# A change to a kernel

A Trainium2 kernel in raw Bass. Each change is traced through the code before it is run; then its result is given, and at the end why.

## The inputs

From the reference program:

~~~python
kernel_name = 'mk_dlrm_tower_d1_rec_r8_2fca9b'
~~~

The reference program's inputs, by name, type and shape:

~~~text
dense_ctx: float32 [512, 16]
ids: int32 [512, 32]
tbl_0: float32 [12500, 256]
tbl_1: float32 [1000, 256]
tbl_2: float32 [1000, 256]
tbl_3: float32 [1250, 256]
tbl_4: float32 [12500, 256]
tbl_5: float32 [12500, 256]
tbl_6: float32 [12500, 256]
tbl_7: float32 [1000, 256]
tbl_8: float32 [12500, 256]
tbl_9: float32 [1000, 256]
tbl_10: float32 [1250, 256]
tbl_11: float32 [1250, 256]
tbl_12: float32 [1000, 256]
tbl_13: float32 [1250, 256]
tbl_14: float32 [1000, 256]
tbl_15: float32 [1000, 256]
tbl_16: float32 [12500, 256]
tbl_17: float32 [1250, 256]
tbl_18: float32 [12500, 256]
tbl_19: float32 [1250, 256]
tbl_20: float32 [12500, 256]
tbl_21: float32 [1250, 256]
tbl_22: float32 [1250, 256]
tbl_23: float32 [1000, 256]
tbl_24: float32 [1000, 256]
tbl_25: float32 [1250, 256]
tbl_26: float32 [1250, 256]
tbl_27: float32 [1250, 256]
tbl_28: float32 [1250, 256]
tbl_29: float32 [1250, 256]
tbl_30: float32 [1000, 256]
tbl_31: float32 [1000, 256]
W_top1: float32 [512, 512]
b_top1: float32 [512]
W_top2: float32 [512, 256]
b_top2: float32 [256]
W_top3: float32 [256, 1]
~~~

## The kernel

This version passes the check below. Parts that the changes do not touch are left out, as marked.

~~~python
from contextlib import ExitStack
import concourse.bass as bass
from concourse import mybir
F32 = mybir.dt.float32
I32 = mybir.dt.int32
U8 = mybir.dt.uint8
ALU = mybir.AluOpType
ACT = mybir.ActivationFunctionType
P = 128
FIELDS = 32
QUADS = P // FIELDS
BATCH = 512
DIM = 256
CHUNKS = DIM // P
GROUPS = BATCH // QUADS
SLOTS = FIELDS // QUADS
H1 = 512
H2 = 256
N1 = H1 // P
N2 = H2 // P
DENSE = 16
ROW_BYTES = DIM * 4
BLOCK = 128
BLOCKS = BATCH // BLOCK
BLOCK_GROUPS = BLOCK // QUADS
HOTS = (0, 4, 4, 2)
HOT = max(HOTS)
HOT_CHUNKS = 8
HOT_BATCH = BATCH - BLOCK
UNIT = tuple((l, b) for b in range(BLOCKS - 1) for l in range(HOT - HOTS[b + 1], HOT))
UNITS = len(UNIT)
UNIT_STEPS = HOT_CHUNKS * CHUNKS
MASKS = 3
COLD = tuple(FIELDS - hot for hot in HOTS)
OWN = tuple(QUADS * cold for cold in COLD)
BLOCK_FETCHES = tuple(BLOCK_GROUPS - hot for hot in HOTS)
FIRST_FETCH = tuple(sum(BLOCK_FETCHES[:b]) for b in range(BLOCKS))
FETCHES = sum(BLOCK_FETCHES)
PAIRS = FETCHES // 2
RING = 24
PARTS = tuple((BLOCK_GROUPS * b + first, BLOCK_GROUPS * b + end) for b in range(BLOCKS)
# ... lines 42 to 44 left out
SET = 32
SETS = BLOCK // SET
FIRST_SET = len(PARTS) - SETS
HALF = FIELDS // 2
FOURS = HALF // QUADS
PACKED = FOURS + 1
ALONE = ((3, 15, 0), (2, 11, 60))
MOVED = ((1, 7, 20, 0), (0, 3, 24, 1))
DENSE_ALONE = 104
MOVES = len(ALONE) + len(MOVED)
SINGLE = (43, 83, 109)
SP_ROWS = 320
ACT_ROWS = P * len(SINGLE) - SP_ROWS
ACT_ROW_PAIRS = range(10, 42)
LOAD = 32
GATHERED = tuple(n for n in range(FETCHES) if n not in SINGLE)
FIRST_IDLE_PASSES = (26, 36)
SET_AT = {52: 0, 55: 1}
SUM_AT = {56: 0}
def block_of(fetch):
    return max(b for b in range(BLOCKS) if fetch >= FIRST_FETCH[b])
def group_of(fetch):
    b = block_of(fetch)
    return BLOCK_GROUPS * b + fetch - FIRST_FETCH[b]
def groups_by(pair):
    fetch = 2 * pair + 2
    return group_of(fetch) if fetch < FETCHES else GROUPS
def last_pair(b):
    return (FIRST_FETCH[b] + BLOCK_FETCHES[b]) // 2 - 1
# ... lines 74 to 88 left out
DOTS_AT = dots_by_pair()
MOVE_AT = {**{20 + n: ((0, n),) for n in range(MOVES)}, **{34 + n: ((1, n),) for n in range(MOVES)},
# ... lines 91 to 111 left out
MLP_AT = mlp_stages()
def lookups_by_pair():
    at = {}
    pair = 1
    for unit in range(UNITS):
        first = 0
# ... lines 118 to 122 left out
LOOKUP_AT = lookups_by_pair()
UNIT_END = {unit: pair for pair, (unit, _, end) in LOOKUP_AT.items() if end == UNIT_STEPS}
FIRST_USE = {l: min(n for n, (table, _) in enumerate(UNIT) if table == l) for l, _ in UNIT}
UNIT_START = {unit: pair for pair, (unit, first, _) in LOOKUP_AT.items() if first == 0}
LOAD_AT = {1: ("table", 1, 0), 2: ("table", 1, 1), 4: ("table", 2, 0), 5: ("table", 2, 1), 6: ("ids", 1),
           7: ("table", 3, 0), 8: ("table", 3, 1), 9: ("ids", 2),
           **{10 + n: ("w1_packed", n) for n in range(PACKED)}, 16: ("w2",),
           **{24 + n: ("w1", n) for n in range(SLOTS)}}
def tower_kernel(nc, ids, single_ids, hot_ids, hot_tables, tables, dense, w1, w1_packed, w2, vectors, y):
    with ExitStack() as ctx:
        def sb(name, shape, dt=F32):
            return ctx.enter_context(nc.sbuf_tensor(name, shape, dt))
        def psum(name, shape):
            return ctx.enter_context(nc.psum_tensor(name, shape, F32))
        def sem(name):
            return ctx.enter_context(nc.semaphore(name))
        ids_sb = sb("ids_sb", [P, 2, FETCHES], I32)
        idx = sb("idx", [P, FETCHES], I32)
        ident = sb("ident", [P, P])
# ... lines 142 to 155 left out
        w1_sb = sb("w1_sb", [P, SLOTS, H1])
        w1_packed_sb = sb("w1_packed_sb", [P, PACKED, H1])
        w2_sb = sb("w2_sb", [P, N1, H2])
        vec_sb = sb("vec_sb", [P, N1 + 2 * N2])
        h1 = sb("h1", [P, N1, BLOCK])
        sums = sb("sums", [P, SETS, H1])
        adder = sb("adder", [P, SET])
        h2 = sb("h2", [P, N2, BLOCK])
        y_row = sb("y_row", [1, BATCH])
        single_u8 = single_rows[:].bitcast(U8)
        tables_u8 = tables.rearrange("r d -> (r d)").bitcast(U8)
        b1 = vec_sb[:, 0:N1]
        b2 = vec_sb[:, N1:N1 + N2]
        w3 = vec_sb[:, N1 + N2:N1 + 2 * N2]
        xt_ps = psum("xt_ps", [P, 2, CHUNKS, 2, P])
        gram_ps = psum("gram_ps", [P, 3, 16, FIELDS])
        hot_ps = psum("hot_ps", [P, 4, BLOCK])
        act_ps = psum("act_ps", [P, 4, BLOCK])
        dve_ps = psum("dve_ps", [P, 4, BLOCK])
        h1_ps = [act_ps[:, 0, :], dve_ps[:, 0, :], act_ps[:, 1, :], dve_ps[:, 1, :]]
        h2_ps = [act_ps[:, 2, :], dve_ps[:, 2, :]]
        y_ps = dve_ps[0:1, 3, :]
        hot_bank = hot_ps[:].rearrange("p a b -> p (a b)")
        last_ps = [xt_ps[:, PAIRS % 2, 0, 0, :], hot_ps[:, 0, :]]
        last_shared_ps = [xt_ps[:, PAIRS % 2, 0:1, 0:1, OWN[-1]:P], hot_ps[:, 0:1, OWN[-1]:P].unsqueeze(1)]
        last_banks = [gram_ps[:, n].rearrange("p a b -> p (a b)")[:, 0:H1 // 2]
                      for n in ((len(PARTS) - 2) % 3, (len(PARTS) - 3) % 3)]
        ids_loaded = sem("ids_loaded")
        single_loaded = sem("single_loaded")
        hot_ids_loaded = [sem(f"hot_ids_loaded_{n}") for n in range(BLOCKS - 1)]
        hot_loaded = [[sem(f"hot_loaded_{l}_{n}") for n in range(2)] for l in range(HOT)]
# ... lines 187 to 189 left out
        z_zeroed = sem("z_zeroed")
# ... lines 191 to 203 left out
        hot_copied = sem("hot_copied")
# ... lines 205 to 211 left out
        hot_placed_last = sem("hot_placed_last")
        gram_done = sem("gram_done")
        adder_ready = sem("adder_ready")
        set_done = sem("set_done")
        set_copied = sem("set_copied")
        last_set_done = sem("last_set_done")
        last_set_act = sem("last_set_act")
        last_set_dve = sem("last_set_dve")
        z_dve = sem("z_dve")
        z_act = sem("z_act")
        h1_done = sem("h1_done")
        h1_act = sem("h1_act")
        h1_dve = sem("h1_dve")
        h2_done = sem("h2_done")
        h2_act = sem("h2_act")
        h2_dve = sem("h2_dve")
        y_done = sem("y_done")
        y_copied = sem("y_copied")
        y_stored = sem("y_stored")
        z_by_quad = z[:].rearrange("p s (g q) -> p q g s", q=QUADS)
        def copy_dots(copy, quads, part, piece):
            first, end = PARTS[part]
            for q, jq in [(q, jq) for q in quads for jq in range(QUADS)][piece[0]:piece[1]]:
# ... lines 235 to 246 left out
        def copy_own(copy, pair, places):
            bank = pair % 2
            if block_of(2 * pair) == 0:
                return copy(xt[:, bank, :, places].rearrange("p k l q f -> p (k l q f)"),
                            xt_ps[:, bank, :, places].rearrange("p k l r -> p (k l r)"))
            b = block_of(2 * pair)
            return copy(xt[:, bank, :, places].rearrange("p k l q f -> p (k l) q f")[:, :, :, 0:COLD[b]],
                        xt_ps[:, bank, :, places, 0:OWN[b]].rearrange("p k l (q f) -> p (k l) q f", q=QUADS))
        def copy_shared(copy, fetch, ps, chunks, count):
            b = block_of(fetch)
            field = fetch - FIRST_FETCH[b]
            to = last_xt[:, b - 1, chunks, 0:HOTS[b]].rearrange("p k g q f -> p k (g q) f")
            return copy(to[:, :, :, field:field + count].rearrange("p k s f -> p k f s"), ps)
        def place_hot(copy, pair):
            s = QUADS * group_of(2 * pair) - BLOCK
            b = block_of(2 * pair)
            return copy(xt[:, pair % 2].rearrange("p k l q f -> p k (l q) f")[:, :, :, COLD[b]:FIELDS],
                        hot_xt[:, :, s:s + 2 * QUADS, HOT - HOTS[b]:HOT])
        def place_hot_last(copy, b):
            s = BLOCK * b - QUADS * HOTS[b]
            return copy(last_xt[:, b - 1, :, 0:HOTS[b]].rearrange("p k g q f -> p k (g q) f")[:, :, :, COLD[b]:FIELDS],
                        hot_xt[:, :, s:s + QUADS * HOTS[b], HOT - HOTS[b]:HOT])
        def fetch_rows(engine, kind, lo, hi):
            _, starts = nc.values_load_multi_w_load_instructions(
                row_at[:, lo:hi], engines=[kind], min_val=0, max_val=(tables.shape[0] - 1) * ROW_BYTES,
                skip_runtime_bounds_check_because="each DMA checks its own address against the table's end")
            for n, start in enumerate(starts):
                at, p = divmod(lo + n, P)
                yield engine.dma_start(single_u8[p:p + 1, at, :], tables_u8[bass.ds(start, ROW_BYTES)]
                                       ).then_inc(single_landed[at], 16)
        block = ctx.enter_context(nc.Block())
        @block.sync
        def _(sp):
            sp.dma_start(ids_sb[:], ids).then_inc(ids_loaded, 16)
            sp.dma_start(single_sb[:], single_ids).then_inc(single_loaded, 16)
            sp.wait_ge(row_at_ready, 1)
            for lo in range(0, SP_ROWS, LOAD):
                for _ in fetch_rows(sp, mybir.EngineType.SP, lo, min(lo + LOAD, SP_ROWS)):
                    pass
            sp.wait_ge(y_copied, BLOCKS)
            sp.dma_start(y.rearrange("b o -> o b"), y_row[:]).then_inc(y_stored, 16)
            sp.wait_ge(y_stored, 16)
        @block.gpsimd
        def _(pool):
            nc.gpsimd.iota(hot_number_i[:], pattern=[[1, HOT_CHUNKS]], base=0,
                           channel_multiplier=HOT_CHUNKS).then_inc(numbered, 1)
            nc.gpsimd.memset(ident[:], 0.0).then_inc(ident_zeroed, 1)
            pool.wait_ge(ident_zeroed, 1)
            nc.gpsimd.affine_select(out=ident[:], in_=ident[:], compare_op=ALU.not_equal, fill=1.0,
                                    base=0, pattern=[[-1, P]], channel_multiplier=1).then_inc(ident_ready, 1)
            pool.wait_ge(idx_ready, 1)
            for n, fetch in enumerate(GATHERED):
                if n == RING:
                    pool.wait_ge(idx_ready, 2)
                if n >= RING:
                    pool.wait_ge(transposed, GATHERED[n - RING] + 1)
                pool.indirect_dma_start(rows[:, n % RING, :], None, tables,
                                        bass.IndirectOffsetOnAxis(idx[:, fetch:fetch + 1], 0)
                                        ).then_inc(rows_landed[n % RING], 16)
        @block.tensor
        def _(pe):
            def fetched(fetch):
                if fetch in SINGLE:
                    n = SINGLE.index(fetch)
                    pe.wait_ge(single_landed[n], 16 * P)
                    return single_rows[:, n, :]
                n = GATHERED.index(fetch)
                pe.wait_ge(rows_landed[n % RING], 16 * (n // RING + 1))
                return rows[:, n % RING, :]
            def transpose_fetch(fetch):
                x = fetched(fetch)
                for k in range(CHUNKS):
                    last = nc.tensor.transpose(xt_ps[:, fetch // 2 % 2, k, fetch % 2, :], x[:, P * k:P * (k + 1)],
                                               ident[:])
                last.then_inc(transposed, 1)
# ... lines 322 to 333 left out
            def gram_fetch(fetch):
                gram_group(group_of(fetch), xt[:, fetch // 2 % 2, :, fetch % 2])
            def gram_last(b):
                pe.wait_ge(hot_placed_last, b)
                for n in range(HOTS[b]):
                    gram_group(BLOCK_GROUPS * (b + 1) - HOTS[b] + n, last_xt[:, b - 1, :, n])
            def wait_placed(pair):
                if block_of(2 * pair) > 0:
                    pe.wait_ge(hot_placed, pair - last_pair(0))
            def gram_pair(pair):
                pe.wait_ge(xt_ready, pair + 1)
                wait_placed(pair)
                for place in range(2):
                    gram_fetch(2 * pair + place)
                b = block_of(2 * pair)
                if b and pair == last_pair(b):
                    gram_last(b)
            def look_up(unit, first, end):
                l, b = UNIT[unit]
                for step in range(first, end):
                    k, c = divmod(step, HOT_CHUNKS)
                    if step == 0:
                        pe.wait_ge(mask_ready, unit + 1)
                        if unit:
                            pe.wait_ge(hot_copied, unit)
                    if unit == FIRST_USE[l] and k == 0 and c % (HOT_CHUNKS // 2) == 0:
                        pe.wait_ge(hot_loaded[l][2 * c // HOT_CHUNKS], 16)
                    last = nc.tensor.matmul(hot_ps[:, k, :], hot_sb[:, l, c, P * k:P * (k + 1)],
                                            mask[:, unit % MASKS, c, :],
                                            start=(c == 0), stop=(c == HOT_CHUNKS - 1))
                if end == UNIT_STEPS:
                    last.then_inc(looked_up, 1)
            def idle(passes):
                for _ in range(passes):
                    nc.tensor.transpose(hot_ps[:, 0, :], ident[:], ident[:])
            def h1_part(b, m, n, count):
                if n == 0:
                    if m == 0 and b:
                        pe.wait_ge(h2_act, b)
                    elif m == 1 and b:
                        pe.wait_ge(y_copied, b)
                    elif m >= 2:
                        pe.wait_ge(h1_dve if m % 2 else h1_act, 2 * b + 1)
                if n == 0 and m == 0:
                    parts = sum(end <= BLOCK_GROUPS * (b + 1) for _, end in PARTS)
# ... lines 379 to 389 left out
                                            start=(s == 0), stop=(s == PACKED - 1))
                if n == count - 1:
                    last.then_inc(h1_done, 1)
            def multiply_set(n, ps, features):
                if n == 0:
                    pe.wait_ge(dense_loaded, 16)
                    pe.wait_ge(w1_loaded, 16 * SLOTS)
                pe.wait_ge(z_dve, FIRST_SET + n + 1)
                pe.wait_ge(z_act, FIRST_SET + n + 1)
                first = BLOCK * (BLOCKS - 1) + SET * n
                for s in range(SLOTS):
                    q = s % QUADS
                    last = nc.tensor.matmul(ps[SET * q:SET * (q + 1), :], z[:, s, first:first + SET],
                                            w1_sb[:, s, features], start=(s < QUADS), stop=(s >= QUADS))
                return last
            def first_sets(n):
                if n:
                    pe.wait_ge(set_copied, n)
                multiply_set(n, hot_bank, slice(0, H1)).then_inc(set_done, 1)
            def add_set(n, m):
                return nc.tensor.matmul(h1_ps[m][:, SET * n:SET * (n + 1)], sums[:, n, P * m:P * (m + 1)], adder[:])
            def add_first_set(n):
                pe.wait_ge(h2_act, BLOCKS - 1)
                pe.wait_ge(y_copied, BLOCKS - 1)
                pe.wait_ge(adder_ready, 1)
                pe.wait_ge(set_copied, n + 1)
                for m in range(N1):
                    add_set(n, m)
            def h2_part(b, m):
                if b == 0:
                    pe.wait_ge(w2_loaded, 16)
                pe.wait_ge(h1_act, 2 * b + 2)
                for k in (0, 2, 1, 3):
                    if m == 0 and k % 2:
                        pe.wait_ge(h1_dve, 2 * b + k // 2 + 1)
                    last = nc.tensor.matmul(h2_ps[m], w2_sb[:, k, P * m:P * (m + 1)],
                                            h1[:, k, :], start=(k == 0), stop=(k == N1 - 1))
                last.then_inc(h2_done, 1)
            def y_all(b):
                if b == 0:
                    pe.wait_ge(vec_loaded, 16)
                pe.wait_ge(h2_dve, b + 1)
                for m in reversed(range(N2)):
                    if m == 0:
                        pe.wait_ge(h2_act, b + 1)
                    last = nc.tensor.matmul(y_ps, w3[:, m:m + 1], h2[:, m, :],
                                            start=(m == N2 - 1), stop=(m == 0))
                last.then_inc(y_done, 1)
            def mlp_at(pair):
                for kind, *what in MLP_AT.get(pair, ()):
                    if kind == "h1":
                        h1_part(*what)
                    elif kind == "h2":
                        h2_part(*what)
                    else:
                        y_all(*what)
# ... lines 446 to 450 left out
            for pair in range(1, PAIRS - 1):
# ... lines 452 to 454 left out
                if pair in LOOKUP_AT:
                    look_up(*LOOKUP_AT[pair])
                mlp_at(pair)
                if pair in SET_AT:
                    first_sets(SET_AT[pair])
                if pair in SUM_AT:
                    add_first_set(SUM_AT[pair])
            gram_pair(PAIRS - 2)
            transpose_fetch(FETCHES - 2)
            x = fetched(FETCHES - 1)
            pe.wait_ge(set_copied, 2)
            for k in range(CHUNKS):
                last = nc.tensor.transpose(last_ps[k], x[:, P * k:P * (k + 1)], ident[:])
            last.then_inc(transposed, 1)
            add_first_set(1)
            pe.wait_ge(xt_ready, PAIRS)
            wait_placed(PAIRS - 1)
            gram_fetch(FETCHES - 2)
            pe.wait_ge(xt_last_dve, 1)
            pe.wait_ge(xt_last_act, 1)
            gram_fetch(FETCHES - 1)
            gram_last(BLOCKS - 1)
            first_sets(SETS - 2)
            for n, ps in enumerate(last_banks):
                multiply_set(SETS - 1, ps, slice(H1 // 2 * n, H1 // 2 * (n + 1))).then_inc(last_set_done, 1)
            add_first_set(SETS - 2)
            pe.wait_ge(last_set_dve, 1)
            add_set(SETS - 1, 0)
            pe.wait_ge(last_set_act, 1)
            add_set(SETS - 1, 2).then_inc(h1_done, 2)
            add_set(SETS - 1, 1)
            add_set(SETS - 1, 3).then_inc(h1_done, 2)
            b = BLOCKS - 1
            for m in range(N2):
                h2_part(b, m)
            y_all(b)
        def last_own(copy, k):
            return copy(xt[:, (PAIRS - 1) % 2, k, 1, :, 0:COLD[-1]],
                        last_ps[k][:, 0:OWN[-1]].rearrange("p (q f) -> p q f", q=QUADS))
        def last_shared(copy, k):
            return copy_shared(copy, FETCHES - 1, last_shared_ps[k], slice(k, k + 1), 1)
        @block.vector
        def _(dve):
            dve.wait_ge(ids_loaded, 16)
            for lo, hi in ((0, RING + 1), (RING + 1, FETCHES)):
                nc.vector.tensor_tensor(idx[:, lo:hi], ids_sb[:, 0, lo:hi], ids_sb[:, 1, lo:hi],
                                        ALU.add).then_inc(idx_ready, 1)
            dve.wait_ge(single_loaded, 16)
            nc.vector.tensor_tensor(row_at[:], single_sb[:, 0, :], single_sb[:, 1, :],
                                    ALU.add).then_inc(row_summed, 1)
            dve.wait_ge(row_summed, 1)
            nc.vector.tensor_scalar(row_at[:], row_at[:], ROW_BYTES, None, ALU.mult).then_inc(row_at_ready, 1)
            nc.vector.memset(z_alone[:], 0.0).then_inc(z_zeroed, 1)
            dve.wait_ge(numbered, 1)
            nc.vector.tensor_copy(hot_number[:], hot_number_i[:]).then_inc(number_ready, 1)
            def make_mask(unit):
                l, b = UNIT[unit]
                if unit == 0:
                    dve.wait_ge(number_ready, 1)
                if unit == 0 or b != UNIT[unit - 1][1]:
                    dve.wait_ge(hot_ids_loaded[b], 16)
                if unit >= MASKS:
                    dve.wait_ge(looked_up, unit - MASKS + 1)
                for c in range(HOT_CHUNKS):
                    last = nc.vector.tensor_scalar(mask[:, unit % MASKS, c, :],
                                                   hot_ids_sb[:, b, l, :],
                                                   hot_number[:, c:c + 1], None, ALU.is_equal)
                last.then_inc(mask_ready, 1)
            def copy_pair(pair):
                dve.wait_ge(transposed, 2 * pair + 2)
                if block_of(2 * pair):
                    copy_shared(nc.vector.tensor_copy, 2 * pair, xt_ps[:, pair % 2, :, :, OWN[block_of(2 * pair)]:P],
                                slice(0, CHUNKS), 2)
                copy_own(nc.vector.tensor_copy, pair, slice(0, 2)).then_inc(xt_ready, 1)
            def dots(part, piece):
                dve.wait_ge(gram_done, PARTS[part][1])
                last = copy_dots(nc.vector.tensor_copy, (0, 1), part, piece)
                if piece[1] == 8:
                    last.then_inc(z_dve, 1)
            def h1_relu(b, m):
                dve.wait_ge(h1_done, N1 * b + m + 1)
                nc.vector.tensor_scalar(h1[:, m, :], h1_ps[m], b1[:, m:m + 1], 0.0,
                                        ALU.add, ALU.max).then_inc(h1_dve, 1)
            def h2_relu(b):
                dve.wait_ge(h2_done, N2 * b + 2)
                nc.vector.tensor_scalar(h2[:, 1, :], h2_ps[1], b2[:, 1:2], 0.0,
                                        ALU.add, ALU.max).then_inc(h2_dve, 1)
            def y_copy(b):
                dve.wait_ge(y_done, b + 1)
                nc.vector.tensor_copy(y_row[:, BLOCK * b:BLOCK * (b + 1)], y_ps).then_inc(y_copied, 1)
            def mlp_behind(pair):
                for kind, b, *what in MLP_AT.get(pair - 1, ()):
                    if kind == "h1" and what[0] % 2 and what[1] == what[2] - 1:
                        h1_relu(b, what[0])
                    elif kind == "h2" and what[0] == 1:
                        h2_relu(b)
                    elif kind == "y":
                        y_copy(b)
            for pair in range(PAIRS - 1):
                if pair == 2:
                    dve.wait_ge(vec_loaded, 16)
                mlp_behind(pair)
                copy_pair(pair)
# ... lines 558 to 565 left out
                if pair == UNIT_END[UNITS - 1]:
                    dve.wait_ge(ident_ready, 1)
                    for q in range(QUADS):
                        here = slice(SET * q, SET * (q + 1))
                        last = nc.vector.tensor_copy(adder[here, :], ident[here, here])
                    last.then_inc(adder_ready, 1)
            part = len(PARTS) - 1
            dve.wait_ge(transposed, FETCHES - 1)
            copy_shared(nc.vector.tensor_copy, FETCHES - 2, xt_ps[:, (PAIRS - 1) % 2, :, 0:1, OWN[-1]:P],
                        slice(0, CHUNKS), 1)
            copy_own(nc.vector.tensor_copy, PAIRS - 1, slice(0, 1)).then_inc(xt_ready, 1)
            dve.wait_ge(transposed, FETCHES)
            last_own(nc.vector.tensor_copy, 0)
            last_shared(nc.vector.tensor_copy, 0).then_inc(xt_last_dve, 1)
            dots(part, (0, 8))
            dve.wait_ge(last_set_done, 1)
            nc.vector.tensor_copy(sums[:, SETS - 1, 0:H1 // 2], last_banks[0]).then_inc(last_set_dve, 1)
            b = BLOCKS - 1
            dve.wait_ge(h1_done, N1 * BLOCKS)
            h1_relu(b, 1)
            h1_relu(b, 3)
            h2_relu(b)
            y_copy(b)
        @block.scalar
        def _(act):
            hot_by_row = hot_tables.rearrange("l (p c) d -> l p c d", c=HOT_CHUNKS)
            def load_table(l, n):
                half = slice(n * HOT_CHUNKS // 2, (n + 1) * HOT_CHUNKS // 2)
                act.dma_start(hot_sb[:, l, half, :], hot_by_row[l, :, half, :]).then_inc(hot_loaded[l][n], 16)
            def load_ids(b):
                act.dma_start(hot_ids_sb[:, b].rearrange("p l n -> p (l n)"),
                              hot_ids[b:b + 1, :].to_broadcast([P, HOT * BLOCK])
                              ).then_inc(hot_ids_loaded[b], 16)
            act.wait_ge(ids_loaded, 16)
            load_ids(0)
            act.wait_ge(rows_landed[0], 16)
            load_table(UNIT[0][0], 0)
            load_table(UNIT[0][0], 1)
            act.dma_start(vec_sb[:], vectors).then_inc(vec_loaded, 16)
            act.wait_ge(z_zeroed, 1)
            act.dma_start(z_alone[DENSE_ALONE:DENSE_ALONE + DENSE, :], dense[0:DENSE, 0:BATCH - BLOCK]).then_inc(dense_alone_loaded, 16)
            act.dma_start(z[0:FIELDS, 0, BATCH - BLOCK:BATCH], dense[:, BATCH - BLOCK:BATCH]
                          ).then_inc(dense_loaded, 16)
            def move_dots(b, n):
                if n == 0:
                    parts = sum(end <= BLOCK_GROUPS * (b + 1) for _, end in PARTS)
                    act.wait_ge(z_dve, parts)
                    act.wait_ge(z_act, parts)
                samples = slice(BLOCK * b, BLOCK * (b + 1))
                if n < len(ALONE):
                    quad, count, first = ALONE[n]
                    to = z_alone[first:first + count * FOURS, samples]
                else:
                    quad, count, first, to_quad = MOVED[n - len(ALONE)]
                    first += FIELDS * to_quad
                    to = z[first:first + count, FOURS:SLOTS, samples]
                act.dma_start(to, z[FIELDS * quad:FIELDS * quad + count, 0:FOURS, samples]).then_inc(moved[b], 16)
            def load_at(pair):
                if pair in LOAD_AT:
                    kind, *what = LOAD_AT[pair]
                    act.wait_ge(transposed, 2 * pair)
                    if kind == "table":
                        load_table(*what)
                    elif kind == "ids":
                        load_ids(*what)
                    elif kind == "w1_packed":
                        act.dma_start(w1_packed_sb[:, what[0], :], w1_packed[:, what[0], :]
                                      ).then_inc(w1_packed_loaded, 16)
                    elif kind == "w1":
                        act.dma_start(w1_sb[:, what[0], :], w1[:, what[0], :]).then_inc(w1_loaded, 16)
                    else:
                        act.dma_start(w2_sb[:], w2.rearrange("(k p) n -> p k n", p=P)).then_inc(w2_loaded, 16)
            def all_rows():
                for lo in range(SP_ROWS, SP_ROWS + ACT_ROWS, LOAD):
                    yield from fetch_rows(act, mybir.EngineType.Activation, lo,
                                          min(lo + LOAD, SP_ROWS + ACT_ROWS))
            rows_left = all_rows()
            def some_rows(pair):
                if pair in ACT_ROW_PAIRS:
                    if pair == ACT_ROW_PAIRS[0]:
                        act.wait_ge(row_at_ready, 1)
                    for _ in range(ACT_ROWS // len(ACT_ROW_PAIRS)):
                        next(rows_left)
            def copy_looked_up(unit):
                l, b = UNIT[unit]
                act.wait_ge(looked_up, unit + 1)
                nc.scalar.copy(hot_xt[:, :, BLOCK * b:BLOCK * (b + 1), l], hot_ps[:, 0:CHUNKS, :]
                               ).then_inc(hot_copied, 1)
            def copy_set(n):
                act.wait_ge(set_done, n + 1)
                nc.scalar.copy(sums[:, n, :], hot_bank).then_inc(set_copied, 1)
            def place(pair):
                if block_of(2 * pair):
                    act.wait_ge(hot_copied, sum(HOTS[:block_of(2 * pair) + 1]))
                    act.wait_ge(gram_done, groups_by(pair - 2))
                    place_hot(nc.scalar.copy, pair).then_inc(hot_placed, 1)
                    b = block_of(2 * pair)
                    if 2 * pair == FIRST_FETCH[b]:
                        place_hot_last(nc.scalar.copy, b).then_inc(hot_placed_last, 1)
            def dots(part, piece):
                act.wait_ge(gram_done, PARTS[part][1])
                last = copy_dots(nc.scalar.copy, (2, 3), part, piece)
                if piece[1] == 8:
                    last.then_inc(z_act, 1)
            def h1_relu(b, m, wait=True):
                if wait:
                    act.wait_ge(h1_done, N1 * b + m + 1)
                nc.scalar.activation(h1[:, m, :], h1_ps[m], ACT.Relu, bias=b1[:, m:m + 1]).then_inc(h1_act, 1)
            def h2_relu(b):
                act.wait_ge(h2_done, N2 * b + 1)
                nc.scalar.activation(h2[:, 0, :], h2_ps[0], ACT.Relu, bias=b2[:, 0:1]).then_inc(h2_act, 1)
            def mlp_behind(pair):
                for kind, b, *what in MLP_AT.get(pair - 1, ()):
                    if kind == "h1" and what[0] % 2 == 0 and what[1] == what[2] - 1:
                        h1_relu(b, what[0])
                    elif kind == "h2" and what[0] == 0:
                        h2_relu(b)
            for pair in range(PAIRS - 1):
                mlp_behind(pair)
                for unit in range(UNITS):
                    if UNIT_END[unit] == pair - 1:
                        copy_looked_up(unit)
                place(pair + 1)
                if pair == 2:
                    act.wait_ge(vec_loaded, 16)
                for part, piece in DOTS_AT.get(pair, ()):
                    dots(part, piece)
                if pair - 1 in SET_AT:
                    copy_set(SET_AT[pair - 1])
                for b, n in MOVE_AT.get(pair, ()):
                    move_dots(b, n)
                load_at(pair)
                some_rows(pair)
            part = len(PARTS) - 1
            act.wait_ge(transposed, FETCHES)
            last_own(nc.scalar.copy, 1)
            last_shared(nc.scalar.copy, 1).then_inc(xt_last_act, 1)
            dots(part, (0, 8))
            copy_set(SETS - 2)
            act.wait_ge(last_set_done, 2)
            nc.scalar.copy(sums[:, SETS - 1, H1 // 2:H1], last_banks[1]).then_inc(last_set_act, 1)
            b = BLOCKS - 1
            act.wait_ge(h1_done, N1 * b + N1 // 2)
            h1_relu(b, 0, False)
            h1_relu(b, 2, False)
            h2_relu(b)
def interaction_weights(w_top1, order):
    import numpy as np
    out = np.zeros((QUADS, FIELDS, SLOTS, w_top1.shape[1]), w_top1.dtype)
    number = np.zeros((FIELDS, FIELDS), np.int64)
    i, j = np.triu_indices(FIELDS, k=1)
    number[i, j] = number[j, i] = np.arange(len(i))
    out[j // SLOTS, i, j % SLOTS] = w_top1[number[order[i], order[j]]]
    out[0, :DENSE, 0] = w_top1[len(i):]
    return out.reshape(P, SLOTS, -1)
def packed_weights(w_top1, order):
    import numpy as np
    out = np.zeros((P, PACKED, w_top1.shape[1]), w_top1.dtype)
    number = np.zeros((FIELDS, FIELDS), np.int64)
    i, j = np.triu_indices(FIELDS, k=1)
    number[i, j] = number[j, i] = np.arange(len(i))
    alone = {quad: first for quad, _, first in ALONE}
    free = {quad: FIELDS * to + first for quad, _, first, to in MOVED}
    for a, b in zip(i, j):
        h, quad, s = b // HALF, b % HALF // FOURS, b % FOURS
        if h:
            at = (FIELDS * quad + a, s)
        elif quad in free:
            at = (free[quad] + a, s)
        else:
            at = (alone[quad] + FOURS * a + s, FOURS)
        out[at] = w_top1[number[order[a], order[b]]]
    out[DENSE_ALONE:DENSE_ALONE + DENSE, FOURS] = w_top1[len(i):]
    return out
def kernel(**inputs):
# ... lines 741 to 744 left out
    tables = [a[f"tbl_{f}"] for f in range(FIELDS)]
    starts = np.cumsum([0] + [len(t) for t in tables[:-1]]).astype(np.int32)
    by_size = sorted(range(FIELDS), key=lambda f: len(tables[f]))
    order = np.array(sorted(by_size[HOT:]) + by_size[:HOT])
# ... lines 749 to 757 left out
    ids = np.stack([a["ids"][sample, field], starts[field]], axis=1)
    dense = np.zeros((FIELDS, BATCH), a["dense_ctx"].dtype)
    dense[:DENSE] = a["dense_ctx"].T
    arrays = {
# ... lines 762 to 766 left out
                                                                    tables[f].dtype)]) for f in order[FIELDS - HOT:]]),
        "tables": np.concatenate(tables, axis=0),
        "dense": dense,
        "w1": interaction_weights(a["W_top1"], order),
        "w1_packed": packed_weights(a["W_top1"], order),
        "w2": np.ascontiguousarray(a["W_top2"]),
        "vectors": np.ascontiguousarray(np.concatenate(
            [a[n].reshape(-1, P) for n in ("b_top1", "b_top2", "W_top3")], axis=0).T),
    }
    nc = bacc.Bacc("TRN2", target_bir_lowering=False, num_devices=1)
    args = [nc.dram_tensor(name, x.shape, mybir.dt.from_np(x.dtype), kind="ExternalInput").ap()
            for name, x in arrays.items()]
    y = nc.dram_tensor("y", (BATCH, 1), F32, kind="ExternalOutput").ap()
# ... lines 780 to 783 left out
~~~

## The check

Each version is built for the chip and then run in the instruction-level simulator with its race detector on. The run must end, and the outputs must be finite and agree with the reference within bounds. A version can fail by a data race, a semaphore race, a deadlock, NaN or inf, wrong values, a read of memory that it has not written, or a refusal by the build. The simulator fills memory that was never written with NaN and refuses most reads of bytes that still belong to an earlier tile.

## Change 1, to the kernel above

~~~diff
--- before.py
+++ after.py
@@ -59,8 +59,9 @@
 LOAD = 32
 GATHERED = tuple(n for n in range(FETCHES) if n not in SINGLE)
 FIRST_IDLE_PASSES = (26, 36)
-SET_AT = {52: 0, 55: 1}
-SUM_AT = {56: 0}
+WIDE = H2 // QUADS
+TAIL = H2 + WIDE
+SETS_AT = {52: ("h1", 0), 53: ("turn", 0), 54: ("h2", 0), 55: ("h1", 1), 56: ("turn", 1), 57: ("h2", 1)}
 def block_of(fetch):
     return max(b for b in range(BLOCKS) if fetch >= FIRST_FETCH[b])
 def group_of(fetch):
@@ -124,11 +125,12 @@
 UNIT_END = {unit: pair for pair, (unit, _, end) in LOOKUP_AT.items() if end == UNIT_STEPS}
 FIRST_USE = {l: min(n for n, (table, _) in enumerate(UNIT) if table == l) for l, _ in UNIT}
 UNIT_START = {unit: pair for pair, (unit, first, _) in LOOKUP_AT.items() if first == 0}
-LOAD_AT = {1: ("table", 1, 0), 2: ("table", 1, 1), 4: ("table", 2, 0), 5: ("table", 2, 1), 6: ("ids", 1),
+TAIL_AT = 17
+LOAD_AT = {TAIL_AT: ("tail",), 1: ("table", 1, 0), 2: ("table", 1, 1), 4: ("table", 2, 0), 5: ("table", 2, 1), 6: ("ids", 1),
            7: ("table", 3, 0), 8: ("table", 3, 1), 9: ("ids", 2),
            **{10 + n: ("w1_packed", n) for n in range(PACKED)}, 16: ("w2",),
            **{24 + n: ("w1", n) for n in range(SLOTS)}}
-def tower_kernel(nc, ids, single_ids, hot_ids, hot_tables, tables, dense, w1, w1_packed, w2, vectors, y):
+def tower_kernel(nc, ids, single_ids, hot_ids, hot_tables, tables, dense, w1, w1_packed, w2, vectors, tail, y):
     with ExitStack() as ctx:
         def sb(name, shape, dt=F32):
             return ctx.enter_context(nc.sbuf_tensor(name, shape, dt))
@@ -158,7 +160,12 @@
         w2_sb = sb("w2_sb", [P, N1, H2])
         vec_sb = sb("vec_sb", [P, N1 + 2 * N2])
         h1 = sb("h1", [P, N1, BLOCK])
-        sums = sb("sums", [P, SETS, H1])
+        tail_sb = sb("tail_sb", [P, TAIL])
+        set_sums = sb("set_sums", [P, SETS, P])
+        set_h1 = sb("set_h1", [P, SETS, QUADS, SET])
+        set_terms = sb("set_terms", [P, SETS, WIDE])
+        set_parts = sb("set_parts", [P, SETS])
+        first_row = sb("first_row", [P, SET])
         adder = sb("adder", [P, SET])
         h2 = sb("h2", [P, N2, BLOCK])
         y_row = sb("y_row", [1, BATCH])
@@ -167,6 +174,8 @@
         b1 = vec_sb[:, 0:N1]
         b2 = vec_sb[:, N1:N1 + N2]
         w3 = vec_sb[:, N1 + N2:N1 + 2 * N2]
+        b2_row = tail_sb[:, 0:H2]
+        w3_wide = tail_sb[:, H2:TAIL]
         xt_ps = psum("xt_ps", [P, 2, CHUNKS, 2, P])
         gram_ps = psum("gram_ps", [P, 3, 16, FIELDS])
         hot_ps = psum("hot_ps", [P, 4, BLOCK])
@@ -175,11 +184,14 @@
         h1_ps = [act_ps[:, 0, :], dve_ps[:, 0, :], act_ps[:, 1, :], dve_ps[:, 1, :]]
         h2_ps = [act_ps[:, 2, :], dve_ps[:, 2, :]]
         y_ps = dve_ps[0:1, 3, :]
-        hot_bank = hot_ps[:].rearrange("p a b -> p (a b)")
         last_ps = [xt_ps[:, PAIRS % 2, 0, 0, :], hot_ps[:, 0, :]]
         last_shared_ps = [xt_ps[:, PAIRS % 2, 0:1, 0:1, OWN[-1]:P], hot_ps[:, 0:1, OWN[-1]:P].unsqueeze(1)]
-        last_banks = [gram_ps[:, n].rearrange("p a b -> p (a b)")[:, 0:H1 // 2]
+        last_banks = [gram_ps[:, n].rearrange("p a b -> p (a b)")[:, 0:P]
                       for n in ((len(PARTS) - 2) % 3, (len(PARTS) - 3) % 3)]
+        set_sum_ps = [hot_ps[:, 2, :]] * (SETS - 1) + [last_banks[0]]
+        set_turned_ps = [hot_ps[:, 3, :]] * (SETS - 1) + [last_banks[1]]
+        set_h2_ps = [act_ps[:, 3, 0:WIDE]] * (SETS - 1) + [dve_ps[:, 0, 0:WIDE]]
+        set_y_ps = [xt_ps[0:1, n // (SETS - 1), 0, 0, SET * n:SET * (n + 1)] for n in range(SETS)]
         ids_loaded = sem("ids_loaded")
         single_loaded = sem("single_loaded")
         hot_ids_loaded = [sem(f"hot_ids_loaded_{n}") for n in range(BLOCKS - 1)]
@@ -212,11 +224,16 @@
         hot_placed_last = sem("hot_placed_last")
         gram_done = sem("gram_done")
         adder_ready = sem("adder_ready")
-        set_done = sem("set_done")
+        tail_loaded = sem("tail_loaded")
+        set_summed = sem("set_summed")
         set_copied = sem("set_copied")
-        last_set_done = sem("last_set_done")
-        last_set_act = sem("last_set_act")
-        last_set_dve = sem("last_set_dve")
+        last_copied_dve = sem("last_copied_dve")
+        set_turned = sem("set_turned")
+        set_h1_act = sem("set_h1_act")
+        last_h1_dve = sem("last_h1_dve")
+        set_h2_done = sem("set_h2_done")
+        set_parts_dve = sem("set_parts_dve")
+        set_y_done = sem("set_y_done")
         z_dve = sem("z_dve")
         z_act = sem("z_act")
         h1_done = sem("h1_done")
@@ -283,7 +300,7 @@
             for lo in range(0, SP_ROWS, LOAD):
                 for _ in fetch_rows(sp, mybir.EngineType.SP, lo, min(lo + LOAD, SP_ROWS)):
                     pass
-            sp.wait_ge(y_copied, BLOCKS)
+            sp.wait_ge(y_copied, BLOCKS + 1)
             sp.dma_start(y.rearrange("b o -> o b"), y_row[:]).then_inc(y_stored, 16)
             sp.wait_ge(y_stored, 16)
         @block.gpsimd
@@ -390,31 +407,62 @@
                                             start=(s == 0), stop=(s == PACKED - 1))
                 if n == count - 1:
                     last.then_inc(h1_done, 1)
-            def multiply_set(n, ps, features):
+            def set_h1_sums(n):
                 if n == 0:
                     pe.wait_ge(dense_loaded, 16)
                     pe.wait_ge(w1_loaded, 16 * SLOTS)
+                    pe.wait_ge(hot_copied, UNITS)
+                elif n < SETS - 1:
+                    pe.wait_ge(set_h1_act, n)
                 pe.wait_ge(z_dve, FIRST_SET + n + 1)
                 pe.wait_ge(z_act, FIRST_SET + n + 1)
                 first = BLOCK * (BLOCKS - 1) + SET * n
                 for s in range(SLOTS):
-                    q = s % QUADS
-                    last = nc.tensor.matmul(ps[SET * q:SET * (q + 1), :], z[:, s, first:first + SET],
-                                            w1_sb[:, s, features], start=(s < QUADS), stop=(s >= QUADS))
-                return last
-            def first_sets(n):
-                if n:
-                    pe.wait_ge(set_copied, n)
-                multiply_set(n, hot_bank, slice(0, H1)).then_inc(set_done, 1)
-            def add_set(n, m):
-                return nc.tensor.matmul(h1_ps[m][:, SET * n:SET * (n + 1)], sums[:, n, P * m:P * (m + 1)], adder[:])
-            def add_first_set(n):
-                pe.wait_ge(h2_act, BLOCKS - 1)
-                pe.wait_ge(y_copied, BLOCKS - 1)
-                pe.wait_ge(adder_ready, 1)
-                pe.wait_ge(set_copied, n + 1)
-                for m in range(N1):
-                    add_set(n, m)
+                    for m in range(N1):
+                        last = nc.tensor.matmul(set_sum_ps[n][SET * m:SET * (m + 1), :], z[:, s, first:first + SET],
+                                                w1_sb[:, s, P * m:P * (m + 1)],
+                                                start=(s == 0), stop=(s == SLOTS - 1))
+                last.then_inc(set_summed, 1)
+            def set_turn(n):
+                if n == SETS - 1:
+                    pe.wait_ge(last_copied_dve, 1)
+                else:
+                    pe.wait_ge(set_copied, n + 1)
+                nc.tensor.transpose(set_turned_ps[n], set_sums[:, n, :], ident[:]).then_inc(set_turned, 1)
+            def set_h2(n):
+                if n == 0:
+                    pe.wait_ge(tail_loaded, 16)
+                    pe.wait_ge(adder_ready, 1)
+                    pe.wait_ge(h2_act, BLOCKS - 1)
+                elif n == SETS - 1:
+                    pe.wait_ge(y_copied, BLOCKS - 1)
+                else:
+                    pe.wait_ge(set_parts_dve, n)
+                for t in range(QUADS):
+                    nc.tensor.matmul(set_h2_ps[n][SET * t:SET * (t + 1), :], first_row[:],
+                                     b2_row[:, WIDE * t:WIDE * (t + 1)], start=True, stop=False)
+                if n == SETS - 1:
+                    pe.wait_ge(last_h1_dve, 1)
+                else:
+                    pe.wait_ge(set_h1_act, n + 1)
+                for k in range(N1):
+                    for t in range(QUADS):
+                        last = nc.tensor.matmul(set_h2_ps[n][SET * t:SET * (t + 1), :], set_h1[:, n, k, :],
+                                                w2_sb[:, k, WIDE * t:WIDE * (t + 1)],
+                                                start=False, stop=(k == N1 - 1))
+                last.then_inc(set_h2_done, 1)
+            def set_y(n):
+                pe.wait_ge(set_parts_dve, n + 1)
+                nc.tensor.matmul(set_y_ps[n], set_parts[:, n:n + 1], adder[:]).then_inc(set_y_done, 1)
+            def set_at(pair):
+                if pair in SETS_AT:
+                    kind, n = SETS_AT[pair]
+                    if kind == "h1":
+                        set_h1_sums(n)
+                    elif kind == "turn":
+                        set_turn(n)
+                    else:
+                        set_h2(n)
             def h2_part(b, m):
                 if b == 0:
                     pe.wait_ge(w2_loaded, 16)
@@ -455,18 +503,14 @@
                 if pair in LOOKUP_AT:
                     look_up(*LOOKUP_AT[pair])
                 mlp_at(pair)
-                if pair in SET_AT:
-                    first_sets(SET_AT[pair])
-                if pair in SUM_AT:
-                    add_first_set(SUM_AT[pair])
+                set_at(pair)
             gram_pair(PAIRS - 2)
             transpose_fetch(FETCHES - 2)
             x = fetched(FETCHES - 1)
-            pe.wait_ge(set_copied, 2)
+            pe.wait_ge(set_h1_act, 2)
             for k in range(CHUNKS):
                 last = nc.tensor.transpose(last_ps[k], x[:, P * k:P * (k + 1)], ident[:])
             last.then_inc(transposed, 1)
-            add_first_set(1)
             pe.wait_ge(xt_ready, PAIRS)
             wait_placed(PAIRS - 1)
             gram_fetch(FETCHES - 2)
@@ -474,20 +518,16 @@
             pe.wait_ge(xt_last_act, 1)
             gram_fetch(FETCHES - 1)
             gram_last(BLOCKS - 1)
-            first_sets(SETS - 2)
-            for n, ps in enumerate(last_banks):
-                multiply_set(SETS - 1, ps, slice(H1 // 2 * n, H1 // 2 * (n + 1))).then_inc(last_set_done, 1)
-            add_first_set(SETS - 2)
-            pe.wait_ge(last_set_dve, 1)
-            add_set(SETS - 1, 0)
-            pe.wait_ge(last_set_act, 1)
-            add_set(SETS - 1, 2).then_inc(h1_done, 2)
-            add_set(SETS - 1, 1)
-            add_set(SETS - 1, 3).then_inc(h1_done, 2)
-            b = BLOCKS - 1
-            for m in range(N2):
-                h2_part(b, m)
-            y_all(b)
+            set_h1_sums(SETS - 2)
+            set_h1_sums(SETS - 1)
+            set_turn(SETS - 2)
+            set_turn(SETS - 1)
+            set_y(0)
+            set_y(1)
+            set_h2(SETS - 2)
+            set_h2(SETS - 1)
+            set_y(SETS - 2)
+            set_y(SETS - 1)
         def last_own(copy, k):
             return copy(xt[:, (PAIRS - 1) % 2, k, 1, :, 0:COLD[-1]],
                         last_ps[k][:, 0:OWN[-1]].rearrange("p (q f) -> p q f", q=QUADS))
@@ -505,6 +545,7 @@
             dve.wait_ge(row_summed, 1)
             nc.vector.tensor_scalar(row_at[:], row_at[:], ROW_BYTES, None, ALU.mult).then_inc(row_at_ready, 1)
             nc.vector.memset(z_alone[:], 0.0).then_inc(z_zeroed, 1)
+            nc.vector.memset(z[0:FIELDS, 0, BATCH - BLOCK:BATCH], 1.0).then_inc(z_zeroed, 1)
             dve.wait_ge(numbered, 1)
             nc.vector.tensor_copy(hot_number[:], hot_number_i[:]).then_inc(number_ready, 1)
             def make_mask(unit):
@@ -542,7 +583,15 @@
             def y_copy(b):
                 dve.wait_ge(y_done, b + 1)
                 nc.vector.tensor_copy(y_row[:, BLOCK * b:BLOCK * (b + 1)], y_ps).then_inc(y_copied, 1)
+            def set_sum_terms(n):
+                if n == 0:
+                    dve.wait_ge(tail_loaded, 16)
+                dve.wait_ge(set_h2_done, n + 1)
+                nc.vector.scalar_tensor_tensor(set_terms[:, n, :], set_h2_ps[n], 0.0, w3_wide, ALU.max, ALU.mult,
+                                               accum_out=set_parts[:, n:n + 1]).then_inc(set_parts_dve, 1)
             def mlp_behind(pair):
+                if SETS_AT.get(pair - 1, ("", 0))[0] == "h2":
+                    set_sum_terms(SETS_AT[pair - 1][1])
                 for kind, b, *what in MLP_AT.get(pair - 1, ()):
                     if kind == "h1" and what[0] % 2 and what[1] == what[2] - 1:
                         h1_relu(b, what[0])
@@ -567,8 +616,9 @@
                     dve.wait_ge(ident_ready, 1)
                     for q in range(QUADS):
                         here = slice(SET * q, SET * (q + 1))
-                        last = nc.vector.tensor_copy(adder[here, :], ident[here, here])
-                    last.then_inc(adder_ready, 1)
+                        nc.vector.tensor_copy(adder[here, :], ident[here, here])
+                    nc.vector.tensor_copy(first_row[:], ident[:, 0:1].to_broadcast([P, SET])
+                                          ).then_inc(adder_ready, 1)
             part = len(PARTS) - 1
             dve.wait_ge(transposed, FETCHES - 1)
             copy_shared(nc.vector.tensor_copy, FETCHES - 2, xt_ps[:, (PAIRS - 1) % 2, :, 0:1, OWN[-1]:P],
@@ -578,14 +628,20 @@
             last_own(nc.vector.tensor_copy, 0)
             last_shared(nc.vector.tensor_copy, 0).then_inc(xt_last_dve, 1)
             dots(part, (0, 8))
-            dve.wait_ge(last_set_done, 1)
-            nc.vector.tensor_copy(sums[:, SETS - 1, 0:H1 // 2], last_banks[0]).then_inc(last_set_dve, 1)
-            b = BLOCKS - 1
-            dve.wait_ge(h1_done, N1 * BLOCKS)
-            h1_relu(b, 1)
-            h1_relu(b, 3)
-            h2_relu(b)
-            y_copy(b)
+            set_sum_terms(1)
+            n = SETS - 1
+            dve.wait_ge(set_summed, SETS)
+            nc.vector.tensor_copy(set_sums[:, n, :], set_sum_ps[n]).then_inc(last_copied_dve, 1)
+            dve.wait_ge(set_turned, SETS)
+            nc.vector.tensor_scalar(set_h1[:, n].rearrange("p m s -> p (m s)"), set_turned_ps[n], 0.0, None,
+                                    ALU.max).then_inc(last_h1_dve, 1)
+            set_sum_terms(SETS - 2)
+            set_sum_terms(SETS - 1)
+            first = BLOCK * (BLOCKS - 1)
+            for half, (lo, hi) in enumerate(((0, SETS - 1), (SETS - 1, SETS))):
+                dve.wait_ge(set_y_done, hi)
+                nc.vector.tensor_copy(y_row[:, first + SET * lo:first + SET * hi],
+                                      xt_ps[0:1, half, 0, 0, SET * lo:SET * hi]).then_inc(y_copied, 1)
         @block.scalar
         def _(act):
             hot_by_row = hot_tables.rearrange("l (p c) d -> l p c d", c=HOT_CHUNKS)
@@ -604,7 +660,8 @@
             act.dma_start(vec_sb[:], vectors).then_inc(vec_loaded, 16)
             act.wait_ge(z_zeroed, 1)
             act.dma_start(z_alone[DENSE_ALONE:DENSE_ALONE + DENSE, :], dense[0:DENSE, 0:BATCH - BLOCK]).then_inc(dense_alone_loaded, 16)
-            act.dma_start(z[0:FIELDS, 0, BATCH - BLOCK:BATCH], dense[:, BATCH - BLOCK:BATCH]
+            act.wait_ge(z_zeroed, 2)
+            act.dma_start(z[0:DENSE, 0, BATCH - BLOCK:BATCH], dense[0:DENSE, BATCH - BLOCK:BATCH]
                           ).then_inc(dense_loaded, 16)
             def move_dots(b, n):
                 if n == 0:
@@ -633,6 +690,8 @@
                                       ).then_inc(w1_packed_loaded, 16)
                     elif kind == "w1":
                         act.dma_start(w1_sb[:, what[0], :], w1[:, what[0], :]).then_inc(w1_loaded, 16)
+                    elif kind == "tail":
+                        act.dma_start(tail_sb[:], tail).then_inc(tail_loaded, 16)
                     else:
                         act.dma_start(w2_sb[:], w2.rearrange("(k p) n -> p k n", p=P)).then_inc(w2_loaded, 16)
             def all_rows():
@@ -652,8 +711,12 @@
                 nc.scalar.copy(hot_xt[:, :, BLOCK * b:BLOCK * (b + 1), l], hot_ps[:, 0:CHUNKS, :]
                                ).then_inc(hot_copied, 1)
             def copy_set(n):
-                act.wait_ge(set_done, n + 1)
-                nc.scalar.copy(sums[:, n, :], hot_bank).then_inc(set_copied, 1)
+                act.wait_ge(set_summed, n + 1)
+                nc.scalar.copy(set_sums[:, n, :], set_sum_ps[n]).then_inc(set_copied, 1)
+            def set_relu(n):
+                act.wait_ge(set_turned, n + 1)
+                nc.scalar.activation(set_h1[:, n].rearrange("p m s -> p (m s)"), set_turned_ps[n],
+                                     ACT.Relu).then_inc(set_h1_act, 1)
             def place(pair):
                 if block_of(2 * pair):
                     act.wait_ge(hot_copied, sum(HOTS[:block_of(2 * pair) + 1]))
@@ -680,6 +743,12 @@
                         h1_relu(b, what[0])
                     elif kind == "h2" and what[0] == 0:
                         h2_relu(b)
+                if pair - 1 in SETS_AT:
+                    kind, n = SETS_AT[pair - 1]
+                    if kind == "h1":
+                        copy_set(n)
+                    elif kind == "turn":
+                        set_relu(n)
             for pair in range(PAIRS - 1):
                 mlp_behind(pair)
                 for unit in range(UNITS):
@@ -690,8 +759,6 @@
                     act.wait_ge(vec_loaded, 16)
                 for part, piece in DOTS_AT.get(pair, ()):
                     dots(part, piece)
-                if pair - 1 in SET_AT:
-                    copy_set(SET_AT[pair - 1])
                 for b, n in MOVE_AT.get(pair, ()):
                     move_dots(b, n)
                 load_at(pair)
@@ -702,14 +769,8 @@
             last_shared(nc.scalar.copy, 1).then_inc(xt_last_act, 1)
             dots(part, (0, 8))
             copy_set(SETS - 2)
-            act.wait_ge(last_set_done, 2)
-            nc.scalar.copy(sums[:, SETS - 1, H1 // 2:H1], last_banks[1]).then_inc(last_set_act, 1)
-            b = BLOCKS - 1
-            act.wait_ge(h1_done, N1 * b + N1 // 2)
-            h1_relu(b, 0, False)
-            h1_relu(b, 2, False)
-            h2_relu(b)
-def interaction_weights(w_top1, order):
+            set_relu(SETS - 2)
+def interaction_weights(w_top1, b_top1, order):
     import numpy as np
     out = np.zeros((QUADS, FIELDS, SLOTS, w_top1.shape[1]), w_top1.dtype)
     number = np.zeros((FIELDS, FIELDS), np.int64)
@@ -717,6 +778,7 @@
     number[i, j] = number[j, i] = np.arange(len(i))
     out[j // SLOTS, i, j % SLOTS] = w_top1[number[order[i], order[j]]]
     out[0, :DENSE, 0] = w_top1[len(i):]
+    out[0, DENSE, 0] = b_top1
     return out.reshape(P, SLOTS, -1)
 def packed_weights(w_top1, order):
     import numpy as np
@@ -767,12 +829,16 @@
                                                                     tables[f].dtype)]) for f in order[FIELDS - HOT:]]),
         "tables": np.concatenate(tables, axis=0),
         "dense": dense,
-        "w1": interaction_weights(a["W_top1"], order),
+        "w1": interaction_weights(a["W_top1"], a["b_top1"], order),
         "w1_packed": packed_weights(a["W_top1"], order),
         "w2": np.ascontiguousarray(a["W_top2"]),
         "vectors": np.ascontiguousarray(np.concatenate(
             [a[n].reshape(-1, P) for n in ("b_top1", "b_top2", "W_top3")], axis=0).T),
     }
+    tail = np.zeros((P, TAIL), a["b_top2"].dtype)
+    tail[0, :H2] = a["b_top2"]
+    tail[:, H2:] = np.repeat(a["W_top3"].reshape(QUADS, WIDE), SET, axis=0)
+    arrays["tail"] = tail
     nc = bacc.Bacc("TRN2", target_bir_lowering=False, num_devices=1)
     args = [nc.dram_tensor(name, x.shape, mybir.dt.from_np(x.dtype), kind="ExternalInput").ap()
             for name, x in arrays.items()]
~~~

### Trace

1. The diff, hunk by hunk.
   - Constants: `WIDE` = 64, `TAIL` = 320. `SETS_AT` gives stages at pairs 52 to 57.
   - `LOAD_AT` gains pair 17. The signature gains `tail`.
   - SBUF: `sums` goes. `tail_sb`, `set_sums`, `set_h1`, `set_terms`, `set_parts`, `first_row` arrive.
   - PSUM views: `set_sum_ps` and `set_turned_ps` (hot bank columns 2 and 3, or two gram banks), `set_h2_ps` (act or dve bank), `set_y_ps` (xt banks).
   - Semaphores: new `set_*`, `last_*`, `tail_loaded`. SP waits `y_copied` for 5.
   - PE: set stages and tail rewritten. DVE: a `z` memset, `set_sum_terms`, `first_row`, new tail. ACT: `set_relu`, 16-row dense load, tail load.
   - Host: `b_top1` in `w1`, array `tail`.

2. Sizes. `sums` frees 8192 bytes a partition. The new tensors take 1280 + 2048 + 2048 + 1024 + 16 + 128 = 6544. SBUF shrinks. No PSUM is added. Pair 17 does not collide with 10 to 14, 16 or 24 to 31.

3. Bias of h1. `memset(z[0:FIELDS, 0, BATCH - BLOCK:BATCH], 1.0)` raises `z_zeroed` to 2. ACT waits for 2, then loads rows 0 to 15, so rows 16 to 31 stay 1.0. Host row 16 of slot 0, quad 0 is `b_top1`. Are rows 17 to 31 zero in `w1`? Slot 0, quad 0 is j = 0, which has no i < j, so yes. Could dots overwrite these rows? `copy_dots` is partly left out. The same 32 rows carried the early dense load, zero rows included, and nothing in the diff alters that function. The memset reaches PE through `z_zeroed`, the DMA and `dense_loaded`. Both increments come from the in-order Vector queue, so the waits for 1 and 2 are unambiguous.

4. Set sums. For n = 0, s = 0: four matmuls, M = 32, N = 128, outputs at partitions 0, 32, 64, 96 of `hot_ps[:, 2, :]`, each with `start=(s == 0)`. Interleaved groups share one bank: does one start wipe another's bits? The Trainium skill says a starting matmul clears its bank only over the 32-partition quadrants it writes. Each m has its own quadrant, so eight slots accumulate properly.

5. Reuse of the hot bank.
   - n = 0 waits `hot_copied` for `UNITS`, after which no lookup copy reads it.
   - Pair 53, `set_turn(0)`, waits `set_copied` 1, so ACT has left column 2.
   - Pair 55, n = 1, waits `set_h1_act` 1, so ACT has left column 3.
   - The final transpose into `hot_ps[:, 0, :]` waits `set_h1_act` 2.
   - `set_h1_sums(2)` waits for 2 as well, and `xt_last_act` was waited before it, covering ACT's reads of column 0.
   
   Two engines never meet in this bank on these orders.

6. Last set. n = 3 waits only for `z_dve` and `z_act` at `FIRST_SET + 4` = `len(PARTS)`. Is that enough for the gram banks? All parts have been copied out by both engines then, and `last_banks` are two older parts' banks. DVE copies bank 0, `last_copied_dve` releases the transpose into bank 1, and DVE waits `set_turned` 4 before reading it.

7. Layout. `set_sums` rows are 32m + sample and its columns are features. Transposed, column 32m + sample holds chunk m, which is exactly `set_h1[:, n, m, sample]`. The later operand `set_h1[:, n, k, :]` is 128 by 32, and `w2_sb[:, k, 64t:64t+64]` matches it, giving 32 by 64 in quadrant t. The bias: `ident[:, 0:1]` broadcast has ones in row 0 only, and `tail[0, :H2]` is `b_top2`, so every sample gets b2. Each quadrant's bias matmul starts; the k = 0 to 3 matmuls do not start and accumulate on it.

8. Bank of `set_h2_ps[0]`: `act_ps[:, 3, 0:64]` shares a bank with `h1_ps[0]`, `h1_ps[2]` and `h2_ps[0]`. Could a start there cut an open MLP group? The stage waits `h2_act` for 3, the Relu of block 2, the last reader of the whole act bank. n = 1 and n = 2 wait `set_parts_dve` for 1 and 2, so DVE has read the previous result. n = 3 uses the dve bank after `y_copied` 3. That stands.

9. Does the wait for `h2_act` 3 at pair 54 block? If block 2's h2 stage were issued after pair 54, PE would wait for ever. `mlp_stages` is left out. The printed fact is that the earlier code waited for the same count, and for `y_copied` 3, at pair 56. Block 2 ends at pair (60 + 28)/2 - 1 = 43. `mlp_at(pair)` precedes `set_at(pair)`, so an h2 at pair 54 still suffices: ACT does it in iteration 55, whose prior `place(55)` needs grams of pairs up to 53, issued already on the gram order that the tail suggests. This stays an open risk, not a finding.

10. The other waits inside the loop.
   - Pair 53 needs ACT's `copy_set(0)`, in `mlp_behind(53)`.
   - Pair 54 needs `set_relu(0)`, in iteration 54.
   - Pair 57 needs `set_relu(1)` in iteration 57 and `set_parts_dve` 1 from DVE's iteration 55.
   
   Each is first in its iteration apart from `set_sum_terms`, which precedes the DVE MLP work and waits only for `set_h2_done`. Stage 57 would be handled at DVE iteration 58, but that loop ends at 57. The explicit `set_sum_terms(1)` in the tail covers it exactly once.

11. `scalar_tensor_tensor`: in0 in PSUM, in1 `w3_wide` in SBUF, so one PSUM tensor input, as the Trainium skill requires of the Vector engine. max with 0.0 then mult by W3, with `accum_out` to a `[P, 1]` fp32 column. The accumulator combine is presumably a sum along the free axis; the printed lines do not name it. `tail_loaded` is waited at n = 0. `np.repeat(reshape(4, 64), 32)` matches row 32t + sample.

12. `set_y`: `set_parts[:, n]` times `adder` sums the four quadrants per sample into 1 by 32. `adder_ready` now rises on the `first_row` copy; the `adder` copies precede it on the same queue, strict FIFO for the Vector engine. xt bank 0 was last read under `xt_ready` 59 and bank 1 under `xt_last_dve`, both waited. Sets 0 to 2 use disjoint columns, and a start clears bits, not data. DVE reads half 0 after count 3 while PE may write set 3 in the other bank.

13. PE and DVE tail order. DVE: dots, terms(1), copy after `set_summed` 4, relu after `set_turned` 4, terms(2), terms(3), y copies. PE: sums 2 and 3 (needs dots), turn 2 (ACT), turn 3 (the copy), y0 and y1 (terms 0 and 1), h2(2), h2(3), y2, y3. No cycle appears.

14. Counts. `y_copied`: three block copies plus two halves = 5 = `BLOCKS + 1`. Waits on the removed `last_set_*`, `set_done` and tail `h1_done` are gone with their increments. The host puts `tail` after `vectors`, as in the signature; the call itself is left out.

15. Weighing: no certain fault. The riskiest new access is the start into the shared act bank at pair 54, closed by `pe.wait_ge(h2_act, BLOCKS - 1)`. What remains is the unseen MLP schedule, which could make that wait a deadlock, and the accumulator's form. The forecast is a pass.

Verdict before the run: it passes the check (chance of passing: 80 in 100).

### Result

The version passed the check. It also gave the right result on a Trainium2 chip.

## Why change 1 passed

A near version failed with a data race:

~~~text
PsumBankConflict: PSUM bank conflict (core 0): Activation READ(act_ps) and the earlier PE WRITE(act_ps) both use PSUM bank 6, partitions 0-31, and nothing orders them: the earlier instruction is PE instruction #1471 and engine Activation is only synchronized with PE instructions through #1466.
Prior Instruction I-3234 :  PE Matmult wait:S[set_copied]>=1 out=[dt.float32@act_ps_set+384:[[512, 128], [1, 128]]] in=[dt.float32@ident_set:[[128, 128], [1, 128]], dt.float32@set_sums_set:[[512, 128], [1, 128]]] start_tensor_calc=True stop_tensor_calc=True is_transpose=True tile_size=(128, 128) tile_position=(0, 0)  update:S[set_turned]++1
[cut]
~~~

From that version to this one (the hunks that bear on the fault; 7 others are left out):

~~~diff
--- before.py
+++ after.py
@@ -189,8 +189,8 @@
         last_banks = [gram_ps[:, n].rearrange("p a b -> p (a b)")[:, 0:P]
                       for n in ((len(PARTS) - 2) % 3, (len(PARTS) - 3) % 3)]
-        set_sum_ps = [hot_ps[:, 2, :], hot_ps[:, 3, :], hot_ps[:, 1, :], last_banks[0]]
-        set_turned_ps = [act_ps[:, 3, :]] * (SETS - 1) + [last_banks[1]]
-        set_h2_ps = [dve_ps[:, n % 2, 0:WIDE] for n in range(SETS)]
-        set_y_ps = [y_ps[:, SET * n:SET * (n + 1)] for n in range(SETS)]
+        set_sum_ps = [hot_ps[:, 2, :]] * (SETS - 1) + [last_banks[0]]
+        set_turned_ps = [hot_ps[:, 3, :]] * (SETS - 1) + [last_banks[1]]
+        set_h2_ps = [act_ps[:, 3, 0:WIDE]] * (SETS - 1) + [dve_ps[:, 0, 0:WIDE]]
+        set_y_ps = [xt_ps[0:1, n // (SETS - 1), 0, 0, SET * n:SET * (n + 1)] for n in range(SETS)]
         ids_loaded = sem("ids_loaded")
         single_loaded = sem("single_loaded")
@@ -423,9 +425,8 @@
                 last.then_inc(set_summed, 1)
             def set_turn(n):
-                pe.wait_ge(set_copied, n + 1)
                 if n == SETS - 1:
                     pe.wait_ge(last_copied_dve, 1)
-                elif n:
-                    pe.wait_ge(set_h1_act, n)
+                else:
+                    pe.wait_ge(set_copied, n + 1)
                 nc.tensor.transpose(set_turned_ps[n], set_sums[:, n, :], ident[:]).then_inc(set_turned, 1)
             def set_h2(n):
@@ -433,7 +434,9 @@
                     pe.wait_ge(tail_loaded, 16)
                     pe.wait_ge(adder_ready, 1)
-                    pe.wait_ge(h1_dve, 2 * (BLOCKS - 1))
-                if n >= 2:
-                    pe.wait_ge(set_parts_dve, n - 1)
+                    pe.wait_ge(h2_act, BLOCKS - 1)
+                elif n == SETS - 1:
+                    pe.wait_ge(y_copied, BLOCKS - 1)
+                else:
+                    pe.wait_ge(set_parts_dve, n)
                 for t in range(QUADS):
                     nc.tensor.matmul(set_h2_ps[n][SET * t:SET * (t + 1), :], first_row[:],
~~~

The riskiest place is the act bank. `act_ps` is 4 × 128 fp32, 2048 bytes a partition, so one bank holds `h1_ps[0]`, `h1_ps[2]`, `h2_ps[0]` and column 3. The Trainium skill (PSUM page) forbids two engines in one bank and quadrant at once, whatever the columns.

The near version put the turned sums there: `set_turned_ps = [act_ps[:, 3, :]] * (SETS - 1) + ...`. Its `set_turn(0)` waited only for `set_copied` 1. The message names that transpose, PE #1471 at `act_ps_set+384`, and an Activation read of bank 6 ordered only through PE #1466. Nothing in that wait says that ACT's Relus of block 2 are over. The reading instruction is cut from the message; likely it is `h1_relu` or `h2_relu` of block 2, since `mlp_at(pair)` precedes `set_at(pair)` on PE.

Here the turned sums go to `hot_ps[:, 3, :]`, which the MLP never reads. The act bank is first entered by `set_h2(0)`, behind `pe.wait_ge(h2_act, BLOCKS - 1)`, where the near version's `set_h2(0)`, which came after the transpose and wrote the dve bank, waited for `h1_dve`. Count 3 is the Relu of block 2's `h2_ps[0]`, the last MLP read of that bank on the in-order ACT queue. The hot bank is guarded by `hot_copied`, `set_copied`, `set_h1_act` and, in the tail, `xt_last_act`.

The trace in hindsight. The forecast was right. Step 8 decided it: it named the shared act bank and `h2_act` 3 as its guard; step 5 did the same for the hot bank.

Step 10 is false in "Each is first in its iteration apart from set_sum_terms": in ACT's `mlp_behind` the set stage follows the MLP Relus, while `set_sum_terms` is what comes first in DVE's. It is also false that `set_sum_terms` waits only for `set_h2_done`: for n = 0 it first waits for `tail_loaded`, as step 11 says. The wait counts of step 10 stand.

Step 9 rested on `mlp_stages` and the gram order, both left out; step 11 guessed the accumulator's combine; step 14 left the call in `kernel` open. The pass shows no deadlock there, and right values settle the sum and the argument order. The chip's right result is one observation, beyond the simulator.

To carry over. When a new stage borrows a free column of a PSUM bank, check that its first write waits for the last read of every other column there, in the quadrants it writes, by every other engine; a wait on its own operand does not order the reads that the other engine makes after the increment it counts.
